# A change to a kernel

A Trainium2 kernel in raw Bass. Each change is traced through the code before it is run; then its result is given, and at the end why.

## The inputs

The reference program's inputs, by name, type and shape:

~~~text
x: float32 [4, 1024, 256]
ctx_768: float32 [4, 77, 192]
L0_xattn_Wq: float32 [256, 512]
L0_xattn_Wk: float32 [192, 512]
L0_xattn_Wv: float32 [192, 512]
L0_xattn_Wo: float32 [512, 256]
L0_xattn_bo: float32 [256]
L0_ffn_gate_w: float32 [256, 8]
L0_ffn_w1: float32 [8, 256, 1024]
L0_ffn_b1: float32 [8, 1024]
L0_ffn_w2: float32 [8, 1024, 256]
L0_ffn_b2: float32 [8, 256]
L1_xattn_Wq: float32 [256, 1024]
L1_xattn_Wk: float32 [192, 1024]
L1_xattn_Wv: float32 [192, 1024]
L1_xattn_Wo: float32 [1024, 256]
L1_xattn_bo: float32 [256]
L1_ffn_Wg: float32 [256, 16]
L1_ffn_bg: float32 [16]
L1_ffn_w1: float32 [16, 256, 256]
L1_ffn_b1: float32 [16, 1]
L1_ffn_w2: float32 [16, 256, 256]
L1_ffn_b2: float32 [16, 1]
L1_ffn_w3: float32 [16, 256, 256]
L1_ffn_b3: float32 [16, 1]
~~~

## The kernel

This version passes the check below. Parts that the changes do not touch are left out, as marked.

~~~python
import math
from contextlib import ExitStack
import concourse.bass as bass
from concourse import mybir
F32 = mybir.dt.float32
F32R = mybir.dt.float32r
U32 = mybir.dt.uint32
ALU = mybir.AluOpType
ACT = mybir.ActivationFunctionType
AX_X = mybir.AxisListType.X
P = 128
B, S, D = 4, 1024, 256
# ... lines 13 to 15 left out
DH = 64
KC = DC // DH
# ... lines 18 to 30 left out
E1, K1 = 16, 64
ROUNDS1, JOBS1, SLOTS1, FETCHED1 = K1 // 8, 2 * E1, 8, 10
# ... lines 33 to 40 left out
GELU_CR0, Y_CR0, READ_CR0 = NCK * FT + 2, 4, 2 * TPC
STAGE = max(WC0, HEADS[1] * D)
EPS = 1e-5
LOWEST = -3.0e38
class Program:
    def __init__(self, nc, ctx):
        self.nc, self.ctx = nc, ctx
        self.banks = ctx.enter_context(nc.psum_tensor("banks", [P, 8, 512], F32))
        self.bank = [self.banks[:, i, :] for i in range(8)]
        self.x = self.sb("x_res", [P, B * NT, D])
        self.mean = self.sb("mean", [P, B * NT])
        self.rstd = self.sb("rstd", [P, B * NT])
        self.shift = self.sb("shift", [P, B * NT])
        self.ident = self.sb("ident", [P, P])
        self.route_w = self.sb("route_w", [P, B, TOPK0])
        self.route_i = self.sb("route_i", [P, B, 8], U32)
        R = 2 * E1
        with ExitStack() as over:
            self.ffn_bias = self.sb("ffn_bias", [P, B, D], F32, over)
        with ExitStack() as over:
            self.wide, self.upper = self.sb("f1.wide", [P, 4, P], F32, over), self.sb("f1.upper_s", [P, 4, R], F32, over)
            self.e_arg, self.e_val = (self.sb(f"f1.{nm}", [P, 3, R], F32, over) for nm in ("e_arg", "e_val"))
            self.z_half = self.sb("f1.z_half", [P, 2, R], F32, over)
            self.pick, self.diff, self.diff_picked = (self.sb(f"f1.{nm}", [P, R], F32, over) for nm in ("pick", "diff", "diff_picked"))
        self.sb("ffn_bias_place", [P, B, D])
        with ExitStack() as over:
            self.stage = self.sb("stage", [P, STAGE], F32, over)
        with ExitStack() as over:
            self.xg = self.sb("f1.xg", [P, FETCHED1, D], F32, over)
            self.acts = self.sb("f1.acts", [P, 3, 2, KD * P], F32, over)
        self.sb("stage_place", [P, STAGE])
        self.w_hi, self.w_lo = [], []
        with ExitStack() as over:
            for j in range(TOPK0):
                self.w_hi.append(self.sb(f"f0.w_hi{j}", [P, WC0], F32R, over))
                self.w_lo.append(self.sb(f"f0.w_lo{j}", [P, WC0], F32R, over))
        self.gv = []
        with ExitStack() as over:
            for n in range(2):
                self.gv.append([self.sb(f"{nm}{n}", [P, *shape], F32R, over)
                                for nm, shape in (("g_hi", (KD, GW)), ("g_lo", (KD, GW)), ("v_hi", (NCH, D)), ("v_lo", (NCH, D)))])
                if n == 0:
                    self.sb("between", [P, 2 * WC0 - 2 * KD * GW - 2 * NCH * D], F32, over)
            self.w_next = self.sb("w_next", [P, 2, KC, HEADS[1] // 4 * P], F32, over)
        with ExitStack() as over:
            self.sb("until_w_next", [P, 2 * WC0 + 2 * KD * GW + 2 * NCH * D], F32, over)
            self.row0 = self.sb("f0.row0", [1, D], F32, over)
            self.meanT0 = self.sb("f0.meanT0", [P, KD, P], F32, over)
        with ExitStack() as over:
            self.sb("until_w1", [P, 2 * WC0 - 5 * WC1], F32, over)
            self.w1 = self.sb("f1.w", [P, SLOTS1, WC1], F32, over)
            self.sb("after_w1", [P, 2 * KD * GW + 2 * NCH * D - 3 * WC1], F32, over)
            self.xn_rows = self.sb("f1.xn", [P, NT, D], F32, over)
            self.lg = self.sb("f1.lg", [P, B // 2, CHK], F32, over)
        self.sb("weights", [P, 4 * WC0])
        with ExitStack() as over:
            self.xT_hi, self.xT_lo = self.sb("xT_hi", [P, KD, S], F32R, over), self.sb("xT_lo", [P, KD, S], F32R, over)
        with ExitStack() as over:
            self.w1_x = self.sb("f1.w_x", [P, 2, WC1], F32, over)
        self.sb("xT_place", [P, 2 * KD * S])
        pairs = [heads // 2 for heads in HEADS]
        with ExitStack() as over:
            kv0 = [self.sb(f"{nm}0", [P, pairs[0], B * NC], F32, over) for nm in ("kT", "vT")]
        with ExitStack() as over:
            self.xT_pair = self.sb("f1.xT", [P, 2, KD * 2 * P], F32, over)
            self.left = self.sb("f1.left", [P, CHK], F32, over)
            self.ex1 = self.sb("f1.ex", [P, CHK], F32, over)
# ... lines 108 to 113 stand in the diff
            kv1 = [self.sb(f"{nm}1", [P, pairs[1], B * NC], F32, over) for nm in ("kT", "vT")]
        with ExitStack() as over:
            self.w1_kv = self.sb("f1.w_kv", [P, 3, WC1], F32, over)
        self.sb("kv1_place", [P, 2 * pairs[1] * B * NC])
        self.kT, self.vT = zip(kv0, kv1)
        self.wg = self.sb("choice_wg", [P, KD, 3 * E1])
        self.bg = self.sb("choice_bg", [P, 1])
        self.first_row = self.sb("choice_first_row", [P, B // 2])
        self.bias = self.sb("choice_bias", [P, 3, E1])
        self.const_in, self.bias_in = self.sem("f1_const_in"), self.sem("f1_bias_in")
        self.weights_in = [self.sem(f"weights_in{n}") for n in range(2)]
        self.carry = self.sb("wait_carry", [P, 224])
        self.carries = 0
        self.one = self.sb("one", [P, 1])
    def wait_apart(self, engine, sem, value):
        engine.wait_ge(sem, value)
        spare = self.carry[:, self.carries:self.carries + 1]
        if engine is self.nc.vector:
            ins = engine.memset(spare, 0.0)
        else:
            ins = engine.tensor_tensor(spare, self.one[:], self.one[:], ALU.mult)
        self.carries += 1
        return ins
    def load_choice_constants(self, sp, wg_in, bg_in, first_row_in, b1_in, b2_in, b3_in):
        sp.dma_start(self.wg[:], wg_in.rearrange("(c p) e -> p c e", p=P)).then_inc(self.const_in, 16)
        sp.dma_start(self.bg[:], bg_in).then_inc(self.const_in, 16)
        sp.dma_start(self.first_row[:], first_row_in).then_inc(self.const_in, 16)
        for n, bi in enumerate((b1_in, b2_in, b3_in)):
            sp.dma_start(self.bias[:, n, :], bi.to_broadcast([P, E1])).then_inc(self.bias_in, 16)
    def query_weights(self, layer):
        pairs = HEADS[layer] // 2
        return (self.stage[:, 0:pairs * D].rearrange("p (c n) -> p c n", c=pairs),
                self.stage[:, STAGE // 2:STAGE // 2 + pairs * D].rearrange("p (c n) -> p c n", c=pairs))
    def sb(self, name, shape, dt=F32, ctx=None):
        ctx = ctx or self.ctx
        tile = ctx.enter_context(self.nc.sbuf_tensor(name, shape, dt))
        if -(-math.prod(shape[1:]) // HALF_LINE) % 2:
            ctx.enter_context(self.nc.sbuf_tensor(f"{name}.rest", [P, HALF_LINE], F32))
        return tile
    def sem(self, name):
        return self.ctx.enter_context(self.nc.semaphore(name))
class Front:
    def __init__(self, pr, gate_in, iota_in, w1_in, b1_in, w2_in, b2_in):
        self.pr = pr
        self.gate_in, self.iota_in, self.w1_in, self.b1_in, self.w2_in, self.b2_in = gate_in, iota_in, w1_in, b1_in, w2_in, b2_in
        def sb(nm, shape, dt=F32):
            return pr.sb(f"f0.{nm}", shape, dt)
        def sem(nm):
            return pr.sem(f"f0_{nm}")
        self.b1 = sb("b1", [P, JOBS0, FT])
        self.gate = sb("gate", [P, KD, E0])
        self.b2 = sb("b2", [E0, D])
        self.iota = sb("iota", [P, E0])
        self.mr = sb("mean_rstd", [P, B * NT])
        self.mr_sum = sb("mean_rstd_sum", [P, B])
        self.minus = sb("minus_ones", [P, D])
        self.ones_row = sb("ones_row", [1, P])
        self.ones = sb("ones", [P, 1])
        self.lg = sb("logits", [P, B, E0])
        self.top = sb("top", [P, B, 8])
        self.topi = sb("topi", [P, B, 8])
        self.best = sb("best", [P, B, 8])
        self.ez = sb("ez", [P, B, E0])
        self.tot = sb("tot", [P, B])
        self.rtot = sb("rtot", [P, B])
        self.probs = sb("probs", [P, B, E0])
# ... lines 180 to 231 left out
    def mean_rstd(self, dve, lo, hi):
# ... lines 233 to 235 left out
        dve.tensor_reduce(self.mr_sum[:, lo:hi], self.mr[:, cols].rearrange("p (b t) -> p b t", t=NT), AX_X,
                          ALU.add).then_inc(self.const_set, 1)
    def route_pe(self, pe, n, stage, lo, hi, half_of, sums, row, meanT, logits):
        if stage == 0:
            pe.wait_ge(self.const_set, 4 + n)
            for b in range(lo, hi):
                for k, (weight, rows) in enumerate(sums(b)):
                    pe.matmul(half_of(b)[0:1, :], weight, rows, start=(k == 0), stop=False)
# ... lines 244 to 282 left out
    def route_dve(self, dve, n, stage, lo, hi):
# ... lines 284 to 298 left out
        if stage == 2:
            dve.wait_ge(self.exp_done, n + 1)
            self.then(dve, dve.tensor_reduce(self.tot[:, part], ez[:, part, :], AX_X, ALU.add))
# ... lines 302 to 308 left out
            self.then(dve, dve.tensor_tensor(self.pair[:, part], top[:, part, 0], top[:, part, 1], ALU.add))
# ... lines 310 to 312 left out
        if stage == 3:
# ... lines 314 to 318 left out
            for b in range(lo, hi):
                dve.tensor_tensor(self.comb[:, b, :], hit[:, b, 0, :], hit[:, b, 1, :], ALU.add).then_inc(self.comb_done, 1)
class Choice:
    ROWS = 2 * E1
# ... lines 323 to 325 left out
    def __init__(self, pr):
        self.pr = pr
        def sem(nm):
            return pr.sem(f"f1_{nm}")
# ... lines 330 to 334 left out
        self.args_done, self.rows_made, self.weights_made = sem("args_done"), sem("rows_made"), sem("weights_made")
# ... lines 336 to 341 left out
        pr, cols = self.pr, bass.ts(b, NT)
# ... lines 343 to 350 left out
        pr, t = self.pr, self.TILES[n]
# ... lines 352 to 358 left out
        pr, t = self.pr, self.TILES[n]
# ... lines 360 to 378 left out
    def logits(self, pe, b, g, bank):
# ... lines 380 to 382 left out
        cols = slice(0, 2 * E1) if b % 2 else slice(E1, 3 * E1)
# ... lines 384 to 387 left out
                               skip_group_check=True)
        mm.then_inc(self.logits_done, 1)
    def take(self, dve, b, g, bank):
        lg, new = self.pr.lg[0:self.ALL, b // 2, bass.ts(g, 2 * P)], bank[0:self.ALL, bass.ts(g, 2 * P)]
        dve.wait_ge(self.logits_done, 2 * b + g + 1)
        if b % 2:
            dve.wait_ge(self.lg_taken, 2 * (b - 1) + g + 1)
            ins = dve.tensor_tensor(lg, lg, new, ALU.add)
        else:
            ins = dve.tensor_scalar(lg, new, self.pr.bg[0:self.ALL, 0:1], None, ALU.add)
        ins.then_inc(self.lg_taken, 1)
    def round(self, dve, q, r):
        n, cols = self.ALL, bass.ts(r, 8)
        left = self.pr.left[0:n, :]
        now = left if r else self.pr.lg[0:n, q, :]
        if r == 0:
            dve.wait_ge(self.lg_taken, 4 * q + 4)
            if q:
                dve.wait_ge(self.wide_turned, q)
        dve.max(self.pr.vals[0:n, cols], now).then_inc(self.vals_done, 1)
        dve.wait_ge(self.vals_done, q * ROUNDS1 + r + 1)
        if r == 0:
            dve.tensor_scalar(self.pr.nmax[0:n, :], self.pr.vals[0:n, 0:1], -1.0, None, ALU.mult).then_inc(self.nmax_done, 1)
        ins = dve.max_index(self.pr.idx[0:n, cols], self.pr.vals[0:n, cols], now)
        if r < ROUNDS1 - 1:
            ins = dve.match_replace(left, self.pr.vals[0:n, cols], now, LOWEST)
        self.then(dve, ins)
    def sums(self, act, q):
        n, pr = self.ALL, self.pr
        act.wait_ge(self.nmax_done, q + 1)
        act.activation(pr.ex1[0:n, :], pr.lg[0:n, q, :], ACT.Exp, bias=self.pr.nmax[0:n, :],
                       accum_out=self.pr.tot[0:n, :]).then_inc(self.exp_done, 1)
        if q:
            act.wait_ge(self.wide_turned, q)
        act.activation(self.pr.wide[0:n, 2, :], self.pr.nmax[0:n, :].to_broadcast([n, P]), ACT.Copy).then_inc(self.wide_act, 1)
        act.wait_ge(self.exp_done, 2 * q + 1)
        act.activation(self.pr.wide[0:n, 3, :], self.pr.tot[0:n, :].to_broadcast([n, P]), ACT.Copy).then_inc(self.wide_act, 1)
    def of_rows(self, half):
        return slice(self.ROWS * half, self.ROWS * (half + 1)), slice(None, None, -1) if half else slice(None)
    def widen_values(self, act, q):
        act.wait_ge(self.vals_done, ROUNDS1 * (q + 1))
        for half in range(2):
            at, way = self.of_rows(half)
            act.activation(self.pr.wide[at, 1, :].rearrange("p (a k) -> p a k", a=2),
                           self.pr.vals[at, way].unsqueeze(1).to_broadcast([self.ROWS, 2, K1]), ACT.Copy).then_inc(self.wide_act, 1)
    def widen_rows(self, dve, q):
        for half in range(2):
            at, way = self.of_rows(half)
            dve.tensor_scalar(self.pr.wide[at, 0, :].rearrange("p (a k) -> p a k", a=2),
                              self.pr.idx[at, way].unsqueeze(1).to_broadcast([self.ROWS, 2, K1]), self.pr.first_row[at, q:q + 1], None,
                              ALU.add).then_inc(self.wide_idx, 1)
    def turn_wide(self, pe, q, bank):
        n = self.ALL
        pe.wait_ge(self.wide_act, 4 * q + 4)
        pe.wait_ge(self.wide_idx, 2 * q + 2)
        for v in range(4):
            mm = pe.transpose(bank[:, bass.ts(v, n)], self.pr.wide[0:n, v, :], self.pr.ident[0:n, 0:n])
        mm.then_inc(self.wide_turned, 1)
    def choose(self, dve, q, bank):
        n, R = self.ALL, self.ROWS
        dve.wait_ge(self.wide_turned, q + 1)
        self.then(dve, dve.tensor_copy(self.pr.upper[:], bank[:, 0:4 * n].rearrange("p (v h c) -> p v h c", v=4, h=2)[:, :, 1, :]))
        l_row, l_val, l_nmax = (bank[:, n * v:n * v + R] for v in range(3))
        u_row, u_val, u_nmax = (self.pr.upper[:, v, :] for v in range(3))
        dve.tensor_tensor(self.pr.pick[:], l_val, u_val, ALU.is_ge)
        self.then(dve, dve.tensor_tensor(self.pr.diff[:], l_row, u_row, ALU.subtract))
        self.then(dve, dve.tensor_tensor(self.pr.diff_picked[:], self.pr.diff[:], self.pr.pick[:], ALU.mult))
# ... lines 455 to 460 stand in the diff
        dve.tensor_tensor(self.pr.e_arg[:, 1, :], self.pr.nmax_all[:], l_nmax, ALU.subtract).then_inc(self.args_done, 1)
        dve.tensor_tensor(self.pr.e_arg[:, 2, :], self.pr.nmax_all[:], u_nmax, ALU.subtract).then_inc(self.args_done, 1)
    def exponentials(self, act, q):
        act.wait_ge(self.args_done, 3 * q + 3)
        act.activation(self.pr.e_val[:], self.pr.e_arg[:], ACT.Exp).then_inc(self.exp_done, 1)
    def weigh(self, dve, q, bank):
        n, R = self.ALL, self.ROWS
        dve.wait_ge(self.exp_done, 2 * q + 2)
        for half, part in enumerate((bank[:, 3 * n:3 * n + R], self.pr.upper[:, 3, :])):
            ins = dve.tensor_tensor(self.pr.z_half[:, half, :], part, self.pr.e_val[:, 1 + half, :], ALU.mult)
        self.then(dve, ins)
        self.then(dve, dve.tensor_tensor(self.pr.z[:], self.pr.z_half[:, 0, :], self.pr.z_half[:, 1, :], ALU.add))
        self.then(dve, dve.reciprocal(self.pr.rz[:], self.pr.z[:]))
        for half in range(2):
            at, own = slice(K1 * half, K1 * half + K1), bass.ts(half, E1)
            dve.tensor_tensor(self.pr.gatew1[at, q, :], self.pr.e_val[at, 0, own], self.pr.rz[at, own], ALU.mult).then_inc(self.weights_made, 1)
def attention_phase(pr, block, name, heads, kT, vT, bo_in, load=None, front=None, after=None, choice_constants=None,
                    choice=None, fetch_first=None):
    nc = pr.nc
    groups = heads // GH
    pairs = heads // 2
    PASSES = B * groups
    UNITS = PASSES * NT
    AHEAD = 2
    LAG_T, LAG_AV, LAG_RES, LAG_ST, LAG_AG, LAG_FIN = 2, 3, 4, 6, 8, 9
    STEPS = UNITS + LAG_FIN + 1
    EXTRA = TURNED0 if front else 0
    ROUTE_AT, SPLIT_AT = 3 * NT - 1, 3 * NT + 4
    def place(u):
        q, t = divmod(u, NT)
        return q // groups, q % groups, q % 2, t
    def choosing(s):
        b, t = divmod(s - NT * groups - NT, NT * groups)
        return (b, t) if choice and 0 <= b < B - 1 else (None, None)
    NORMALISED_AT = {1: (0, 1), 2: (2, 3), 3: (4,), 4: (5,), 5: (6,), 6: (7,)}
    CHOICE_ROUNDS = (51, 53, 55, 57, 59, 61, 63, 64) if choice else ()
    SUMS_AT, LAST_ROUND_AT, MERGE_AT = (54, 64, 65) if choice else (-1,) * 3
    def prep_due(u):
        return u < UNITS + EXTRA and (u >= UNITS or place(u)[1] == 0)
    def preps_before(u):
        return sum(prep_due(v) for v in range(u))
    def finishes(u):
        return 0 <= u < UNITS and place(u)[1] == groups - 1
    def passes_done(u):
        return (u + 1) // (NT * groups)
    with ExitStack() as ctx:
        def sb(nm, shape, dt=F32):
            return pr.sb(f"{name}.{nm}", shape, dt, ctx)
        def sem(nm):
            return pr.sem(f"{name}_{nm}")
        def reach(engine, semaphore, count):
            if count > 0:
                engine.wait_ge(semaphore, count)
        layer = HEADS.index(heads)
        wqT, wo = pr.query_weights(layer)
        bo = sb("bo", [P, D])
        vtail = sb("vtail", [P, GP, TAILS])
        g_hi, g_lo, v_hi, v_lo = zip(*pr.gv)
        xT_hi, xT_lo = pr.xT_hi, pr.xT_lo
        ER = 3
        ex = sb("ex", [P, ER, GW])
        en = sb("en", [P, 2, PW])
        pT = sb("pT", [P, 2, PW])
        pT_hi = sb("pT_hi", [P, 2, PW], F32R)
        pT_lo = sb("pT_lo", [P, 2, PW], F32R)
        xn = sb("xn", [P, 2, D])
        mx = sb("mx", [P, 2, GH])
# ... lines 528 to 534 left out
        if load:
            own = KC * pairs // 2 * P
            own_w = [ex[:].rearrange("p a j -> p (a j)")[:, bass.ts(n, own)].rearrange("p (c n) -> p c n", c=KC)
# ... lines 538 to 565 left out
        FULL = NCH - 1
# ... lines 567 to 579 left out
        last_of, at = {}, 0
        def numbered(use, banks):
            nonlocal at
            before = max(last_of.get(k, 0) for k in banks)
            at += 1
            for k in banks:
                last_of[k] = at
            return at - 1, use, banks, before
        FIRST_USES = [numbered(use, banks) for use, banks in FIRST]
        uses = []
        for s in range(UNITS + max(EXTRA - AHEAD, 0)):
# ... lines 591 to 596 left out
            uses.append((now, at))
# ... lines 598 to 604 left out
        def setup(pe, banks, q, j):
            b, g = q // groups, q % groups
            if j < KD:
                for r in range(GP):
                    for odd in range(2):
                        rows = slice(DH * odd, DH * odd + DH)
                        mm = pe.matmul(pr.bank[banks[odd]][:, bass.ts(r, NC)], wqT[rows, g * GP + r, bass.ts(j, P)],
                                       kT[rows, g * GP + r, bass.ts(b, NC)], start=True, stop=True)
                return mm
            for c in V_USES[j - KD]:
                bank, at = pr.bank[banks[c % FULL // 2]], bass.ts(c % 2, D)
                if c < FULL:
                    for odd in range(2):
                        rows = slice(DH * odd, DH * odd + DH)
                        mm = pe.matmul(bank[rows, at], vT[rows, g * GP + c, b * NC:b * NC + DH], wo[rows, g * GP + c, :],
                                       start=True, stop=True)
                else:
                    for r in range(GP):
                        mm = pe.matmul(bank[r * TAILS:(r + 1) * TAILS, at], vtail[:, r, :], wo[:, g * GP + r, :],
# ... lines 624 to 660 left out
        def take_mean(dve, b):
# ... lines 662 to 664 left out
            dve.tensor_scalar(bare_ve[:, b, :], bare_mv[:, b, :, 1], EPS, None, ALU.add).then_inc(bare_ve_done, 1)
# ... lines 666 to 707 left out
        def _(pe):
            def project(n, m):
# ... lines 710 to 716 left out
                if n and m:
                    reach(pe, proj_copied, 2 * (OWN + m - 1))
                elif not n:
                    reach(pe, proj_copied, 2 * (m - 2))
                for c in range(KC):
                    for odd in range(2):
                        rows = slice(DH * odd, DH * odd + DH)
                        mm = pe.matmul(pr.bank[proj_banks(n, m)[odd]][:, 0:B * NC], w[rows, c, bass.ts(pp, P)], cT[rows, c, :],
# ... lines 725 to 730 left out
            def misc(n, use, banks, before):
# ... lines 732 to 735 left out
                reach(pe, misc_free, before)
# ... lines 737 to 741 left out
            def scores(u):
                _, _, p, t = place(u)
                reach(pe, sub_done, u - 1)
                reach(pe, tail_copied, u - 2)
# ... lines 746 to 754 left out
            def probs_transpose(u):
                pe.wait_ge(mul_done, u + 1)
                pe.wait_ge(sub_done, min(u + 2, UNITS))
                reach(pe, pT_copied, u)
# ... lines 759 to 763 left out
            def attend(u):
                p = place(u)[2]
                pe.wait_ge(pT_lo_done, u + 1)
                reach(pe, res_done, u)
# ... lines 768 to 834 left out
        def _(act):
# ... lines 836 to 854 left out
            def probT_copy(u):
                act.wait_ge(tr_done, u + 1)
                reach(act, av_done, u - 1)
# ... lines 858 to 933 left out
        def _(dve):
# ... lines 935 to 949 left out
            def score_sub(u):
                dve.wait_ge(max_done, u + 1)
                reach(dve, mul_done, u + 1 - ER)
# ... lines 953 to 955 left out
            def exp_sum(u):
                dve.wait_ge(exp_done, u + 1)
                dve.tensor_reduce(sm[:, u % 2, :], ex[:, u % ER, 0:GW].rearrange("p (h j) -> p h j", h=GH),
                                  AX_X, ALU.add).then_inc(sum_done, 1)
# ... lines 960 to 962 left out
            def residual(u):
# ... lines 964 to 968 left out
                dve.tensor_tensor(xt, xt, av_bank[:, 0:D], ALU.add).then_inc(res_done, 1)
# ... lines 970 to 978 left out
            def batch_mean(u):
                b, _, p, _ = place(u)
                dve.tensor_copy(pr.mean[:, bass.ts(b, NT)], mv[:, p, :, 0])
                dve.tensor_scalar(ve[:, p, :], mv[:, p, :, 1], EPS, None, ALU.add).then_inc(ve_done, 1)
# ... lines 983 to 1068 left out
        def _(pool):
            def normalise_probs(u):
                pool.wait_ge(rec_done, u + 1)
                reach(pool, tr_done, u - 1)
# ... lines 1073 to 1082 left out
            def add_bo(u):
# ... lines 1084 to 1086 left out
                pool.tensor_tensor(xt, xt, bo[:], ALU.add).then_inc(bo_added, 1)
# ... lines 1088 to 1121 left out
def ffn0_phase(pr, block, fr, att, next_wqT_in, next_wo_in):
# ... lines 1123 to 1132 left out
    with ExitStack() as ctx:
        def sb(nm, shape, dt=F32):
            return pr.sb(f"f0.{nm}", shape, dt, ctx)
        def sem(nm):
            return pr.sem(f"f0_{nm}")
# ... lines 1138 to 1222 left out
        def _(pe):
# ... lines 1224 to 1279 left out
            def body(b, first, last):
                for i in range(HT + LAG if last else HT):
                    if i < HT:
                        hidden(b, i)
                        if first:
                            for n, at in enumerate((COMBT_AT, COMBT2_AT)):
                                if i - at in (0, 1):
                                    weighted_b2(n, i - at)
# ... lines 1288 to 1299 left out
        def _(act):
# ... lines 1301 to 1330 left out
            def body(b, first, last):
                for i in range(HT):
                    gelu(b, i)
                    if first:
                        for n, at in enumerate((COMBT_AT, COMBT2_AT)):
                            if i == at + 1:
# ... lines 1337 to 1345 left out
        def _(dve):
# ... lines 1347 to 1368 left out
            def residual(b, i):
# ... lines 1370 to 1372 left out
                for t in range(TPC):
# ... lines 1374 to 1379 left out
                    dve.scalar_tensor_tensor(out=xt, in0=y_of(i, t), scalar=pr.route_w[:, b + shift, j:j + 1], in1=xt,
                                             op0=ALU.mult, op1=ALU.add).then_inc(y_read, 1)
# ... lines 1382 to 1385 left out
            def batch_stats(b):
# ... lines 1387 to 1392 left out
                dve.tensor_scalar(ve[:], mv[:, :, 1], EPS, None, ALU.add).then_inc(ve_done, 1)
# ... lines 1394 to 1398 left out
            def body(b, first, last):
                for i in range(HT + LAG_RES + 1 if last else HT):
                    if i < HT:
                        split_hidden(b, i)
                        if first:
                            if i == 0:
                                normalise(0, TURNED0)
                            if i == LAG:
                                dve.wait_ge(att["rstd_done"], B)
                                fr.mean_rstd(dve, 1, B)
                            for n, at in enumerate((COMBT_AT, COMBT2_AT)):
                                if i == at:
                                    combT_copy(n)
                            if i == ROUTE_AT + 3:
                                for stage in (0, 1):
                                    fr.route_dve(dve, 1, stage, 1, B)
                            if i - ROUTE_AT - 4 in (0, 1):
                                fr.route_dve(dve, 1, i - ROUTE_AT - 2, 1, B)
                        for t in preps_of_step(i, first, last):
                            if t + 1 < (NT if last else NT + TPC + 1):
                                normalise(b, t + 1)
                            prep_lo(b, t)
                        for piece in split_of_step(i, last):
                            split_lo(b, piece)
                    if (i >= LAG_RES or not first) and (i - LAG_RES) % FT == FT - 1:
                        residual(b, i - LAG_RES)
                    if not first and STATS_AT <= i < AGGR_AT:
                        tile_stats(b - 1, i - STATS_AT)
                    if not first and i == AGGR_AT:
                        batch_stats(b - 1)
            bodies_of(dve, body)
        @block.gpsimd
        def _(pool):
            def add_bias(b, t):
                shift = t // NT
                pr.wait_apart(pool, xn_ready, b * NT + t + 1)
                xt = pr.x[:, b * NT + t, :]
                pool.tensor_tensor(xt, xt, pr.ffn_bias[:, b + shift, :], ALU.add).then_inc(bias_added, 1)
            def rstd(b):
                pr.wait_apart(pool, ve_done, b + 1)
                pool.tensor_tensor(pr.rstd[:, bass.ts(b, NT)], ve[:], power[:], ALU.pow).then_inc(rstd_done, 1)
            pool.memset(power[:], -0.5).then_inc(rstd_done, 1)
            pool.wait_ge(rstd_done, 1)
            pool.wait_ge(att["rstd_done"], B)
            pool.wait_ge(att["res_done"], att["units"])
            for i in range(NT, B * NT):
                b, t = divmod(i, NT)
                n = i - NT
                r = pr.rstd[:, i:i + 1].to_broadcast([P, D])
                to, xt = acc[:, b - 1, t % 2, :], pr.x[:, i, :]
                if t < 2:
                    ins = pool.tensor_tensor(to, xt, r, ALU.mult)
                else:
                    if t >= 4:
                        pool.wait_ge(pool_acc_done, n - 1)
                    pool.tensor_tensor(scaled[:, t % 2, :], xt, r, ALU.mult).then_inc(scaled_done, 1)
                    pool.wait_ge(scaled_done, (b - 1) * (NT - 2) + t - 1)
                    pool.wait_ge(pool_acc_done, n - 1)
                    ins = pool.tensor_tensor(to, to, scaled[:, t % 2, :], ALU.add)
                ins.then_inc(pool_acc_done, 1)
            pool.wait_ge(bias_copied, 1)
            for t in range(TPC):
                add_bias(0, t)
            def body(b, first, last):
                for t in range(TPC, NT):
                    add_bias(b, t)
                if first:
                    pool.wait_ge(bias_copied, 2)
                if not first:
                    rstd(b - 1)
                if not last:
                    for t in range(NT, NT + TPC):
                        add_bias(b, t)
            bodies_of(pool, body)
# ... lines 1473 to 1478 stand in the diff
        self.pr, self.choice, self.xn_dram = pr, choice, xn_dram
        def sem(nm):
            return pr.sem(f"f1_{nm}")
        self.w_in = [sem(f"w_in{n}") for n in range(4)]
        self.xg_in = [sem(f"xg_in{n}") for n in range(FETCHED1)]
        self.in_T, self.in_copied = sem("in_T"), sem("in_copied")
# ... lines 1485 to 1490 stand in the diff
    def number(self, k):
        return sum(q == self.JOBS[k][0] for q, _ in self.JOBS[:k])
    def weights_in(self, n):
        return self.w_in[n % len(self.w_in)], 48 * (n // len(self.w_in) + 1)
    def load_of(self, k):
        q, e = self.JOBS[k]
        return len(self.LOADS) - 1 if q and e == 0 else self.LOADS.index(e)
    def fetch(self, pool, k):
        q, e = self.JOBS[k]
        if self.number(k) == 0:
            pool.wait_ge(self.choice.rows_made, 2 * q + 2)
            pool.wait_ge(self.choice.xn_sent, 32 * (q + 1))
        if k >= FETCHED1:
            pool.wait_ge(self.in_T, k - FETCHED1 + 1)
        pool.indirect_dma_start(self.pr.xg[:, k % FETCHED1, :], None, self.xn_dram[0:(q + 1) * B // 2 * S, :],
                                bass.IndirectOffsetOnAxis(ap=self.pr.rows1[:, q, e:e + 1], axis=0)
                                ).then_inc(self.xg_in[k % FETCHED1], 16)
    def fetch_first(self, pool):
        for k in range(self.EARLY):
            self.fetch(pool, k)
def experts_phase(pr, block, att, choice, ex, y_out, w1_in, w2_in, w3_in):
    nc = pr.nc
    LAST = B - 1
    OUT = ex.OUT
    SUMS_AT, WIDE_AT, EXP_AT = 4, 9, 10
    ROUNDS_BEFORE = {0: (0, 1), 1: (2,), 2: (3, 4), 3: (5,), 4: (6, 7)}
    ADDS = [*range(8), 13, 8, 15, 9, 17, 10, 19, 11, 20, 12, 21, 14, 22, 16, 23, 18, *range(24, JOBS1)]
    FETCHES = [[k] for k in (10, 11, 12)] + [[k, k + 1] for k in range(13, 23, 2)] + [[k] for k in range(23, JOBS1)]
    with ExitStack() as ctx:
        yo = pr.sb("f1.yo", [P, 2, OUT, D], F32, ctx)
        w_last = pr.sb("f1.w_last", [P, 2, WC1], F32, ctx)
        places = [*ex.places, w_last[:, 0, :], w_last[:, 1, :], ex.places[0]]
        xg, acts, bias = pr.xg, pr.acts, pr.bias
        in_bank, h_bank, y_bank = pr.bank[0], [pr.bank[2], pr.bank[3]], [pr.bank[4], pr.bank[5]]
        logits_bank, pair_bank, wide_bank = pr.bank[1], [pr.bank[6], pr.bank[7]], pr.bank[7]
        def reach(engine, semaphore, count):
            if count > 0:
                engine.wait_ge(semaphore, count)
        def act_in(n, k):
            return acts[:, n, k % 2, :]
        @block.sync
        def _(sp):
            def load_weights(first, end):
                for n in range(first, end):
                    e = ex.LOADS[n]
                    done, value = ex.weights_in(n)
                    reach(sp, done, value - 48)
                    for i, w_ap in enumerate((w1_in, w2_in, w3_in)):
                        sp.dma_start(places[e][:, bass.ts(i, KD * D)].rearrange("p (c o) -> p c o", c=KD),
                                     w_ap[e].rearrange("(c p) o -> p c o", p=P)).then_inc(done, 16)
            def send_batch(b):
                sp.wait_ge(choice.xn_done, (b + 1) * NT)
                reach(sp, choice.xn_sent, 16 * b)
                sp.dma_start(ex.xn_dram[b * S:(b + 1) * S, :].rearrange("(t p) d -> p t d", p=P),
                             pr.xn_rows[:]).then_inc(choice.xn_sent, 16)
            def write_batch(b):
                sp.wait_ge(att["res_done"], att["units"] // B * (b + 1))
                reach(sp, choice.x_written, 16 * b)
                sp.dma_start(y_out[b].rearrange("(t p) d -> p t d", p=P),
                             pr.x[:, b * NT:(b + 1) * NT, :]).then_inc(choice.x_written, 16)
            sp.wait_ge(att["res_done"], 1)
            load_weights(0, 2)
            for b in range(2):
                write_batch(b)
                send_batch(b)
            write_batch(2)
            sp.wait_ge(att["res_done"], att["units"] - NT)
# ... lines 1558 to 1566 left out
            sp.wait_ge(ex.y_done, ex.JOBS.index((1, E1 - 1)) + 1)
# ... lines 1568 to 1572 left out
        def _(pe):
            def turn(k):
                pe.wait_ge(ex.xg_in[k % FETCHED1], (k // FETCHED1 + 1) * 16)
                reach(pe, ex.in_copied, k)
# ... lines 1577 to 1582 left out
            def layer(k, n):
# ... lines 1584 to 1586 left out
                reach(pe, ex.relu_done[n], k)
# ... lines 1588 to 1592 left out
            def last_layer(k):
                pe.wait_ge(ex.relu_done[1], k + 1)
                reach(pe, ex.y_ready, k - 1)
# ... lines 1596 to 1602 left out
            for s in range(JOBS1 + 2):
# ... lines 1604 to 1616 left out
                if s + 1 < JOBS1:
                    turn(s + 1)
                if s < JOBS1:
                    layer(s, 0)
                if 1 <= s <= JOBS1:
                    layer(s - 1, 1)
                if s >= 2:
                    last_layer(s - 2)
        @block.scalar
        def _(act):
            def input_copy(k):
                act.wait_ge(ex.in_T, k + 1)
                reach(act, ex.h_done[0], k - 1)
                act.activation(act_in(0, k), in_bank[:, 0:KD * P], ACT.Copy).then_inc(ex.in_copied, 1)
            def relu(k, n):
                e = ex.JOBS[k][1]
                act.wait_ge(ex.h_done[n], k + 1)
                reach(act, ex.y_done if n else ex.h_done[1], k - 1)
                act.activation(act_in(n + 1, k), h_bank[n][:, 0:KD * P], ACT.Relu,
                               bias=bias[:, n, e:e + 1]).then_inc(ex.relu_done[n], 1)
            choice.exponentials(act, 0)
            act.wait_ge(pr.bias_in, 48)
            input_copy(0)
            for s in range(JOBS1 + 1):
                if s == 1:
                    for j in range(4):
                        choice.copy_pair(act, LAST, j, pair_bank[j % 2])
                if s + 1 < JOBS1:
                    input_copy(s + 1)
                if s < JOBS1:
                    relu(s, 0)
                if s >= 1:
                    relu(s - 1, 1)
                if s == SUMS_AT:
                    choice.sums(act, 1)
                if s == WIDE_AT - 1:
                    choice.widen_values(act, 1)
                if s == EXP_AT:
                    choice.exponentials(act, 1)
        @block.vector
        def _(dve):
            def weigh(k):
                (q, e), n = ex.JOBS[k], ex.number(k)
                dve.wait_ge(ex.y_done, k + 1)
                if n >= OUT:
                    dve.wait_ge(ex.added[q], 16 * (n - OUT + 1))
                dve.tensor_scalar(yo[:, q, n % OUT, :], y_bank[k % 2][:, 0:D], bias[:, 2, e:e + 1],
                                  pr.gatew1[:, q, e:e + 1], ALU.add, ALU.mult).then_inc(ex.y_ready, 1)
            choice.weigh(dve, 0, wide_bank)
            for n in range(NT):
                choice.normalise_dve(dve, LAST, n, att["rstd_done"])
            for g in range(2):
                choice.take(dve, LAST, g, logits_bank)
            dve.wait_ge(choice.weights_made, 2)
            for k in range(JOBS1):
                for r in ROUNDS_BEFORE.get(k, ()):
                    choice.round(dve, 1, r)
                if k == 5:
                    choice.widen_rows(dve, 1)
                if k == 6:
                    choice.choose(dve, 1, wide_bank)
                if k == 9:
                    choice.weigh(dve, 1, wide_bank)
                if k == Experts.ALONE:
                    dve.wait_ge(choice.weights_made, 4)
                weigh(k)
        @block.gpsimd
        def _(pool):
            def add_out(k):
                (q, e), n = ex.JOBS[k], ex.number(k)
# ... lines 1687 to 1693 stand in the diff
            for k in range(ex.EARLY, FETCHED1):
                ex.fetch(pool, k)
            for n, k in enumerate(ADDS):
# ... lines 1697 to 1704 stand in the diff
        wqT, wk, wv, wo, bo = zip(a0, a1)
        w1, b1, w2, b2 = f0
        fr = Front(pr, gate_in, iota_in, w1, b1, w2, b2)
        with nc.Block() as block:
            att = attention_phase(pr, block, "a0", HEADS[0], pr.kT[0], pr.vT[0], bo[0],
                                  load=(x_in, ident_in, ctxT_in, wk, wv, wqT[0], wo[0]), front=fr)
            ffn = ffn0_phase(pr, block, fr, att, wqT[1], wo[1])
            wg, bg, first_row, w1, b1, w2, b2, w3, b3 = f1
            choice = Choice(pr)
            ex = Experts(pr, choice, xn_dram)
            att = attention_phase(pr, block, "a1", HEADS[1], pr.kT[1], pr.vT[1], bo[1], after=ffn,
                                  choice_constants=(wg, bg, first_row, b1, b2, b3), choice=choice, fetch_first=ex.fetch_first)
            experts_phase(pr, block, att, choice, ex, y_out, w1, w2, w3)
def layout(inputs):
    import numpy as np
    def arr(name):
        return np.asarray(inputs[name])
    def whole(a):
        return np.ascontiguousarray(a)
    out = {
        "x_in": arr("x"),
        "ident_in": np.eye(P, dtype=np.float32),
        "iota_in": whole(np.broadcast_to(np.arange(E0, dtype=np.float32), (P, E0))),
        "ctxT_in": whole(np.tile(arr("ctx_768").transpose(2, 0, 1).reshape(KC, DH, B * NC).transpose(1, 0, 2), (2, 1, 1))),
        "gate_in": arr("L0_ffn_gate_w"),
        "f0_w1": arr("L0_ffn_w1"),
        "f0_b1": whole(arr("L0_ffn_b1").reshape(E0, FT, P).transpose(0, 2, 1)),
        "f0_w2": arr("L0_ffn_w2"),
        "f0_b2": arr("L0_ffn_b2"),
    }
    for layer in (0, 1):
        a = f"L{layer}_xattn_"
        out[f"a{layer}_wqT"] = whole(arr(a + "Wq").T)
        for w in ("k", "v"):
            halves = arr(a + "W" + w).reshape(KC, DH, HEADS[layer] // 4, 2, P).transpose(3, 1, 0, 2, 4)
            out[f"a{layer}_w{w}"] = halves.reshape(P, KC, HEADS[layer] // 4 * P)
        out[f"a{layer}_wo"] = arr(a + "Wo")
        out[f"a{layer}_bo"] = arr(a + "bo").reshape(1, D)
    pad = np.zeros((D, E1), np.float32)
    out["f1_wg"] = np.concatenate([pad, arr("L1_ffn_Wg"), pad], axis=1)
    out["f1_bg"] = np.tile(arr("L1_ffn_bg"), NCK * B).reshape(P, 1)
    first = np.arange(NCK)[:, None, None] * CHK + np.arange(B).reshape(2, B // 2).T[None] * S
    out["f1_first_row"] = np.tile(np.repeat(first, E1, axis=1).reshape(-1, 2), (2, 1)).astype(np.float32)
    for n in (1, 2, 3):
        out[f"f1_w{n}"] = arr(f"L1_ffn_w{n}")
        out[f"f1_b{n}"] = arr(f"L1_ffn_b{n}").reshape(1, E1)
    return {k: whole(v) for k, v in out.items()}
def build_all(nc, a, out):
    att = [[a[f"a{n}_{w}"] for w in ("wqT", "wk", "wv", "wo", "bo")] for n in (0, 1)]
    build(nc, a["x_in"], a["ident_in"], a["iota_in"], a["ctxT_in"], att[0], a["gate_in"],
          [a["f0_w1"], a["f0_b1"], a["f0_w2"], a["f0_b2"]], att[1],
          [a[k] for k in ("f1_wg", "f1_bg", "f1_first_row", "f1_w1", "f1_b1", "f1_w2", "f1_b2", "f1_w3", "f1_b3")],
          nc.dram_tensor("xn_rows", [B * S, D], F32).ap(), out)
def kernel(**inputs):
    import numpy as np
    from concourse import bacc
    from concourse.bass_utils import run_bass_kernel_spmd
    nc = bacc.Bacc("TRN2", target_bir_lowering=False, num_devices=1)
    arrays = layout(inputs)
    aps = {k: nc.dram_tensor(k, v.shape, mybir.dt.from_np(v.dtype), kind="ExternalInput").ap() for k, v in arrays.items()}
    out = nc.dram_tensor("out", (B, S, D), F32, kind="ExternalOutput").ap()
    build_all(nc, aps, out)
    r = run_bass_kernel_spmd(nc, [arrays], core_ids=[0])
    return np.asarray(r.results[0]["out"])
~~~

## The check

Each version is built for the chip and then run in the instruction-level simulator with its race detector on. The run must end, and the outputs must be finite and agree with the reference within bounds. A version can fail by a data race, a semaphore race, a deadlock, NaN or inf, wrong values, a read of memory that it has not written, or a refusal by the build. The simulator fills memory that was never written with NaN and refuses most reads of bytes that still belong to an earlier tile.

## Change 1, to the kernel above

~~~diff
--- before.py
+++ after.py
@@ -108,6 +108,7 @@
             self.vals, self.idx = self.sb("f1.vals", [P, K1], F32, over), self.sb("f1.idx", [P, K1], U32, over)
             self.best, self.nmax_all, self.z, self.rz = (self.sb(f"f1.{nm}", [P, R], F32, over) for nm in ("best", "nmax_all", "z", "rz"))
             self.rows1, self.gatew1 = self.sb("f1.rows", [P, B // 2, E1], U32, over), self.sb("f1.gatew", [P, B // 2, E1], F32, over)
+            self.rows_last = self.sb("f1.rows_last", [K1, E1], U32, over)
             self.nmax, self.tot = self.sb("f1.nmax", [P, 1], F32, over), self.sb("f1.tot", [P, 1], F32, over)
         self.sb("kv0_place", [P, 2 * pairs[0] * B * NC])
         with ExitStack() as over:
@@ -455,6 +456,8 @@
         for half in range(2):
             at, own = slice(K1 * half, K1 * half + K1), bass.ts(half, E1)
             dve.tensor_tensor(self.pr.rows1[at, q, :], u_row[at, own], self.pr.diff_picked[at, own], ALU.add).then_inc(self.rows_made, 1)
+        if q:
+            dve.tensor_tensor(self.pr.rows_last[:], u_row[at, own], self.pr.diff_picked[at, own], ALU.add).then_inc(self.rows_made, 1)
         dve.tensor_tensor(self.pr.nmax_all[:], l_nmax, u_nmax, ALU.min)
         self.then(dve, dve.tensor_tensor(self.pr.best[:], l_val, u_val, ALU.max))
         dve.tensor_tensor(self.pr.e_arg[:, 0, :], self.pr.best[:], self.pr.nmax_all[:], ALU.add).then_inc(self.args_done, 1)
@@ -1473,6 +1476,7 @@
         return {"rstd_done": rstd_done, "y_read": (y_read, B * HT // FT * TPC + READ_CR)}
 class Experts:
     OUT, EARLY, ALONE = 8, 4, 12
+    HALVES = 8
     JOBS = [(0, e) for e in range(ALONE)] + [(q, e) for e in range(ALONE, E1) for q in range(2)] + [(1, e) for e in reversed(range(ALONE))]
     LOADS = [0, 1, 2, 3, 4, 10, 11, 12, 5, 6, 7, 8, 9, 13, 14, 15, 0]
     def __init__(self, pr, choice, xn_dram):
@@ -1485,6 +1489,7 @@
         self.h_done, self.relu_done = ([sem(f"{nm}{n}") for n in range(2)] for nm in ("h_done", "relu_done"))
         self.y_done, self.y_ready = sem("y_done"), sem("y_ready")
         self.added = [sem(f"added{q}") for q in range(2)]
+        self.half_added = [sem(f"half_added{h}") for h in range(2)]
         pr = self.pr
         self.places = [pr.w1[:, n, :] for n in (3, 4, 0, 1, 2, 5, 6, 7)] + [pr.w1_x[:, n, :] for n in range(2)]
         self.places += [pr.w1_kv[:, n, :] for n in range(3)]
@@ -1687,7 +1692,17 @@
                 pool.wait_ge(ex.y_ready, k + 1)
                 if n == 0:
                     pool.wait_ge(choice.x_written, 32 * (q + 1))
-                reach(pool, ex.added[q], 16 * n)
+                reach(pool, ex.added[q], 16 * (min(n, E1 - ex.HALVES) if q else n))
+                if k >= JOBS1 - ex.HALVES:
+                    for h in range(2):
+                        reach(pool, ex.half_added[h], 16 * (n - E1 + ex.HALVES))
+                        if h and n == E1 - ex.HALVES:
+                            pool.wait_ge(choice.rows_made, 5)
+                        rows = pr.rows_last[:, e:e + 1] if h else pr.rows1[0:K1, 1, e:e + 1]
+                        pool.indirect_dma_start(y_out.rearrange("b s d -> (b s) d"), bass.IndirectOffsetOnAxis(ap=rows, axis=0),
+                                                yo[K1 * h:K1 * (h + 1), 1, n % OUT, :], None, compute_op=ALU.add
+                                                ).then_inc(ex.half_added[h], 16)
+                    return
                 pool.indirect_dma_start(y_out.rearrange("b s d -> (b s) d"),
                                         bass.IndirectOffsetOnAxis(ap=pr.rows1[:, q, e:e + 1], axis=0),
                                         yo[:, q, n % OUT, :], None, compute_op=ALU.add).then_inc(ex.added[q], 16)
@@ -1697,8 +1712,9 @@
                 add_out(k)
                 for later in FETCHES[n] if n < len(FETCHES) else ():
                     ex.fetch(pool, later)
-            for q in range(2):
-                pool.wait_ge(ex.added[q], 16 * E1)
+            pool.wait_ge(ex.added[0], 16 * E1)
+            for h in range(2):
+                pool.wait_ge(ex.half_added[h], 16 * ex.HALVES)
 def build(nc, x_in, ident_in, iota_in, ctxT_in, a0, gate_in, f0, a1, f1, xn_dram, y_out):
     with ExitStack() as ctx:
         pr = Program(nc, ctx)
~~~

### Trace

1. The diff, hunk by hunk.
- Program: new SBUF tile `rows_last`, [64, 16] uint32, placed between `gatew1` and `nmax`/`tot` in the overlay on the `kv0` place.
- `choose`: for q = 1, one more VectorE add into `rows_last`, incrementing `rows_made`.
- Experts: constant `HALVES = 8`.
- Experts: two semaphores `half_added`.
- `add_out`: the wait on `added[1]` is capped; jobs from k = 24 issue two 64-partition scatters.
- Tail: the last wait on `added[1]` becomes waits on `half_added[0]` and `half_added[1]`.

2. Space in the overlay. Does it outgrow `kv0_place` and reach the `kv1` tiles, live in layer 1? The constants NC, HEADS, KD, CHK and HALF_LINE stand in lines left out, so this is a reconstruction. `f1_bg` fills P rows with `NCK * B` copies of 16, so NCK = 2 and CHK = 512. The tail matmul's output starts at `r * TAILS`; with TAILS = 32, GP = 4 and GH = 8. Heads of 8 and 16 and NC = 77 are plausible, giving a place of 2*4*308 = 2464 floats, 9856 bytes per partition. The overlay is `xT_pair` 1024, `left` 512, `ex1` 512, `vals` and `idx` 128, the four R tiles 128, `rows1` and `gatew1` 64, together 2368 floats. `rows_last` adds 16. With HALF_LINE = 8 floats, `nmax` and `tot` take 16 each: 2416 floats, 9664 bytes. With HALF_LINE = 16, `rows_last` takes 32 and `nmax` and `tot` at most 32 each: at most 2464 floats, 9856 bytes. Both fit under these constants. Only `nmax` and `tot` move, by 64 or 128 bytes inside the dead layer 0 K/V bytes. A residual risk remains because the constants are not printed.

3. The new VectorE add. Which `at` and `own` does it use? They leak from the loop with half = 1: `at` = 64:128, `own` = 16:32. Inputs `u_row[at, own]` and `diff_picked[at, own]` are [64, 16] float32 in SBUF, both starting at partition 64, so the two-input quadrant hazard does not apply. The output is [64, 16] at partition 0. The Trainium skill's VectorE hold model judges input and output start quadrants separately, so a shifted output is an ordinary held instruction. The float32 to uint32 conversion is that of the `rows1` line just above it. `upper` and `diff_picked` were closed by `self.then` before the loop, and the following `nmax_all` and `best` lines write neither input.

4. Are the values right for half 1? `widen_rows` and `widen_values` duplicate the 64 choices as `a=2`, so after `turn_wide` partitions 0:64 and 64:128 both hold ranks 0..63 for all 32 columns. Half 1 takes the columns of the pair's second batch. `rows_last[p]` therefore equals `rows1[64 + p, 1]`, and the matching data is `yo[64 + p, 1, ...]`. The slice `yo[K1 * h:K1 * (h + 1), 1, n % OUT, :]` at h = 1 is exactly 64:128. The pairing is correct.

5. Count of `rows_made`. q = 0 gives 2. q = 1 gives 3, 4 for the halves and 5 for `rows_last`. `fetch` for q = 1 waits for `2 * q + 2` = 4. Can the fifth increment stand in for one of the first four? All five are on VectorE, a strict FIFO, and the new one follows both halves, so 4 still means both halves of `rows1` are written. The wait for 5 can be met only by the last. Closed.

6. Job numbers. JOBS: k = 0..11 are q = 0; k = 12..19 alternate; k = 20..31 are q = 1, e = 11..0. For q = 1, k = 13, 15, 17, 19 have n = 0..3, and k = 20..31 have n = 4..15. `k >= JOBS1 - ex.HALVES` is k >= 24, n = 8..15. `ADDS` visits q = 1 as 13, 15, 17, 19, 20, 21, 22, 23, 24..31, in increasing n. Exactly eight full scatters raise `added[1]`, to 128.

7. Waits in `add_out`.
- k = 23, n = 7: `added[1]` >= 112, then the full scatter raises it to 128.
- k = 24, n = 8: `16 * min(8, 8)` = 128, so every full scatter has landed. Half 0 has no further wait. Half 1 waits for `rows_made` 5.
- k = 25, n = 9: each half waits for 16 on its own semaphore.
- k = 31, n = 15: each waits for 112; each ends at 128.

The tail waits `16 * ex.HALVES` = 128 on both. Each semaphore has one DMA in flight, since the preceding count is reached before the next issue, so early engine increments of a later DMA cannot fill the count.

8. Does any VectorE wait want more of `added[1]` than 128? `weigh` waits for `16 * (n - OUT + 1)`, OUT = 8: n = 8 wants 16, n = 12 wants 80, n = 15 wants 128. All come from n = 0..7. Slots 0..7 of `yo[:, 1]` are refilled by n = 8..15 and never again, so no wait on `half_added` is needed there. n = 15 waits on scatter n = 7, whose `y_ready` 24 comes earlier. For q = 0 the counts stay at 16 per job. No cycle.

9. DRAM ordering. The two halves of one job are unordered with each other. Do they touch the same bytes? `first` gives c*512 + (2q + bb)*1024, so half 0 names rows of batch 2 and half 1 rows of batch 3. They are disjoint. This matters: the Trainium skill's DMA page warns that an accumulate loses another's write to the same bytes. Successive jobs in one half can share rows and are ordered by `half_added[h]`; the step from full to split scatters is ordered by `added[1]` 128. q = 0 scatters touch batches 0 and 1. The rows first written by the plain DMA are covered by `x_written` 64 at n = 0 of q = 1, earlier on the same queue.

10. Operands of the new scatters. SWDGE is the route for accumulating and indirect DMAs. The index APs are [64, 1] uint32 starting at partition 0 in both cases; the data for h = 1 starts at partition 64. Is an index column on other partitions than the data legal? The Trainium skill does not say; the index is a separate operand holding one entry per row of the source, 64 for 64. `y_ready` k + 1 orders the VectorE write of `yo`. `rows1[0:K1, 1]` was made before `fetch` of k = 13, which waited on this queue.

11. Semaphores: two more, out of the 256 on the core, of which some are reserved. The total cannot be formed from printed lines. `return` leaves only `add_out`, so the fetch loop continues; `FETCHES` has 3 + 5 + 9 = 17 entries, all consumed by early adds.

12. Whether a left-out sync line waits for `added[1]` above 128 cannot be seen. The printed waits are all reachable. The riskiest access is the half 1 scatter reading `rows_last` beside the half 0 scatter; `pool.wait_ge(choice.rows_made, 5)` closes the read, and the disjoint batches close the write. Remaining doubts are the unprinted overlay constants and the offset between index and data partitions. The forecast is a pass.

Verdict before the run: it passes the check (chance of passing: 84 in 100).

### Result

The version passed the check. It also gave the right result on a Trainium2 chip.

## Why change 1 passed

A near version failed with a data race:

~~~text
RaceCondition: Single-core race (core 0)
READ(out) without proper synchronization with prior op WRITE(out) that updates f1_added0 to 144, but this READ only waited on f1_added0 >= 128. Both are SDMA packets (numbered per (queue, engine) ring, over the whole run, in the order their producers registered them): prior is packet #33 on SWDGE queue 0 (qPoolDynamic) engine 6; current is packet #37 on SWDGE queue 0 (qPoolDynamic) engine 1: different SDMA engines of one queue, and nothing but a waited semaphore orders packets across engines. Remedy: wait the earlier DMA's semaphore before issuing the later one, or keep every packet of one des [cut]
[cut]
~~~

From that version to this one:

~~~diff
--- before.py
+++ after.py
@@ -1693,5 +1693,5 @@
                 if n == 0:
                     pool.wait_ge(choice.x_written, 32 * (q + 1))
-                reach(pool, ex.added[q], 16 * min(n, E1 - ex.HALVES))
+                reach(pool, ex.added[q], 16 * (min(n, E1 - ex.HALVES) if q else n))
                 if k >= JOBS1 - ex.HALVES:
                     for h in range(2):
~~~

The easiest place to break is the cap in the wait before each scatter. `compute_op=ALU.add` reads its destination in `out` and writes it later, so scatters that can name the same rows must each wait for the previous one's full count.

The q = 1 jobs make only eight full scatters, so `added[1]` stops at 128 and later jobs must wait on `half_added[h]`. The q = 0 jobs make sixteen full scatters on `added[0]`, which reaches 256. `(min(n, E1 - ex.HALVES) if q else n)` caps only q = 1. For q = 0, n = 9 it waits for 144.

The near version has `min(n, E1 - ex.HALVES)` for both. There, q = 0, n = 9 waits for 128 while scatter n = 8 is raising `added[0]` to 144. The message says this: prior op to 144, READ(out) waited only for 128, on different SDMA engines. The rule comes from the message and from the Trainium skill's DMA page, which says that one queue does not order DMAs and that an accumulate beside another access of the same bytes must wait for the earlier semaphore.

The two halves of one job may overlap, because `first` puts them in batches 2 and 3.

The trace in hindsight. The forecast was right. Steps 7 and 9 decide it for q = 1: the recount gives 128 on `added[1]` at k = 24, 112 on each half at k = 31, and disjoint batches for the two halves. For the q = 0 side of the cap, step 8 has only "For q = 0 the counts stay at 16 per job"; the wait of 144 at n = 9 is never traced, and step 12 names another access as the riskiest. Step 2 rested on guessed constants and step 12 on unseen sync lines. The passes settle that the overlay does no harm and that index rows at partition 0 work with data at partition 64, in the simulator and on the chip.

To carry over. When a change caps a semaphore wait because one stream of accumulating scatters moves to other semaphores, check for every stream sharing that line that each scatter still waits for the full count of the previous one that can touch its rows.
